# A change to a kernel

A Trainium2 kernel in raw Bass. Each change is traced through the code before it is run; then its result is given, and at the end why.

## The inputs

The reference program's inputs, by name, type and shape:

~~~text
dense_ctx: float32 [1024, 16]
ids: int32 [1024, 32]
tbl_0: float32 [125000, 64]
tbl_1: float32 [125000, 64]
tbl_2: float32 [125000, 64]
tbl_3: float32 [1250, 64]
tbl_4: float32 [1000, 64]
tbl_5: float32 [1000, 64]
tbl_6: float32 [12500, 64]
tbl_7: float32 [12500, 64]
tbl_8: float32 [1000, 64]
tbl_9: float32 [12500, 64]
tbl_10: float32 [1000, 64]
tbl_11: float32 [1250, 64]
tbl_12: float32 [12500, 64]
tbl_13: float32 [1250, 64]
tbl_14: float32 [1000, 64]
tbl_15: float32 [1250, 64]
tbl_16: float32 [1000, 64]
tbl_17: float32 [12500, 64]
tbl_18: float32 [12500, 64]
tbl_19: float32 [12500, 64]
tbl_20: float32 [12500, 64]
tbl_21: float32 [1250, 64]
tbl_22: float32 [1000, 64]
tbl_23: float32 [1000, 64]
tbl_24: float32 [1250, 64]
tbl_25: float32 [1000, 64]
tbl_26: float32 [1250, 64]
tbl_27: float32 [1000, 64]
tbl_28: float32 [1250, 64]
tbl_29: float32 [1250, 64]
tbl_30: float32 [1000, 64]
tbl_31: float32 [1000, 64]
W_top1: float32 [208, 512]
b_top1: float32 [512]
W_top2: float32 [512, 256]
b_top2: float32 [256]
W_top3: float32 [256, 1]
L0_rec_W0: float32 [128, 1024]
L0_rec_b0: float32 [128]
L0_rec_W1: float32 [128, 2048]
L0_rec_b1: float32 [128]
~~~

## The kernel

This version passes the check below.

~~~python
import numpy as np
import concourse.bass as bass
from concourse import mybir
from contextlib import ExitStack
F32 = mybir.dt.float32
I32 = mybir.dt.int32
ALU = mybir.AluOpType
ACT = mybir.ActivationFunctionType
AX = mybir.AxisListType
P = 128
BATCH, FIELDS, DIM, DENSE = 1024, 32, 64, 16
OUT = 128
HID = OUT // 2
QUADS = P // FIELDS
ROWS = 16
COLS = ROWS * DIM
BLOCKS = BATCH // ROWS
BANK = 512
HALVES = COLS // BANK
ROTS = FIELDS // QUADS
L0_FULL = ROTS // 2
LOW = ROTS // 2
LEFT = FIELDS // 2
HBLKS = HID // FIELDS
PAIR = 2
HALF = ROTS // PAIR
L0_STEPS = LOW // PAIR
L1_STEPS = HBLKS * HALF
STEPS = L0_STEPS + L1_STEPS
RING = 4
SPLIT = (0, 2, 4, 5, 6)
POOL_SPLIT = (0, 2, 4, 6)
DVE_SPLIT = 5
PARTS = 3
NS, NPS = len(SPLIT), len(POOL_SPLIT)
L1_ORDER = (1, 0, 3, 2, 5, 4, 7, 6)
F32R = mybir.dt.float32r
GROUP = 4
GROUPS = FIELDS // GROUP
AHEAD = 3
TILES = BATCH // P
TILE_BLOCKS = P // ROWS
assert GROUPS == TILE_BLOCKS and HBLKS == HALVES == PAIR
PITCH = BATCH * DIM + 1024
H1, H2 = 512, 256
C1, C2 = H1 // P, H2 // P
MN = BATCH // BANK
def l0_base(n):
    return L0_STEPS + (n - 1) * STEPS
def l1_base(n):
    return n * STEPS + 2 * L0_STEPS
def l1_used(n, k):
    return l1_base(n) + L1_ORDER.index(k) + 1
def is_past(n, m):
    return not isinstance(n, int) or n > m
def is_first(n):
    return not is_past(n, 0)
LAST = BLOCKS - 1
LAST_BASE = l1_base(LAST) - L0_STEPS
L1_SLOT = [l1_base(b) % RING for b in range(2)]
assert 2 * STEPS % RING == 0
def cin_mlp(nc, ids, dense_t, w0_first, w0_second, w0l_first, w0l_second, w1, b0, b1, w_top1, b_top1, w_top2, b_top2, w_top3,
            tables, y):
    ctx = ExitStack()
    with ctx:
        def sb(name, shape, dt=F32):
            return ctx.enter_context(nc.sbuf_tensor(name, shape, dt))
        def pb(name, shape):
            return ctx.enter_context(nc.psum_tensor(name, shape, F32))
        def sem(name):
            return ctx.enter_context(nc.semaphore(name))
        fields_dram = nc.dram_tensor("fields_dram", (2 * FIELDS, PITCH), F32).ap()
        idx_first = sb("idx_first", [P, FIELDS], I32)
        idx = [sb(f"idx{g}", [P, GROUP], I32) for g in range(GROUPS)]
        emb = sb("emb", [P, FIELDS, DIM])
        rot_low = [sb(f"rot_low{b}", [P, LOW, COLS]) for b in range(2)]
        rot_high = sb("rot_high", [P, ROTS - LOW, COLS])
        xrep = sb("xrep", [P, COLS])
        prod = [sb(f"prod{r}", [P, PAIR, COLS]) for r in range(RING)]
        relu = sb("relu", [P, 2, COLS])
        relu0, relu1 = relu[:, 0, :], relu[:, 1, :]
        zh = [sb(f"zh{u}", [P, PAIR, COLS], F32R) for u in range(PARTS)]
        zl = [sb(f"zl{u}", [P, PAIR, COLS], F32R) for u in range(PARTS)]
        left_x = sb("left_x", [P, BANK])
        left_y = sb("left_y", [P, BANK])
        left_z = sb("left_z", [P, BANK])
        left_parts = sb("left_parts", [P, BANK], F32R)
        w0_sb = sb("w0_sb", [P, LOW, OUT])
        w0b_sb = sb("w0b_sb", [P, LOW, OUT])
        w0l_sb = sb("w0l_sb", [P, HALVES, OUT])
        w0lb_sb = sb("w0lb_sb", [P, HALVES, OUT])
        w0l_parts = sb("w0l_parts", [P, HALVES, OUT], F32R)
        w1h = sb("w1h", [P, NS * PAIR, OUT], F32R)
        w1l = sb("w1l", [P, NS * PAIR, OUT], F32R)
        w1_sb = sb("w1_sb", [P, L1_STEPS * PAIR, OUT])
        b0_sb = sb("b0_sb", [P, 1])
        b1_sb = sb("b1_sb", [P, 1])
        wt1_sb = sb("wt1_sb", [P, 2, H1])
        bt1_sb = sb("bt1_sb", [P, C1])
        wt2_sb = sb("wt2_sb", [P, C1, H2])
        bt2_sb = sb("bt2_sb", [P, C2])
        wt3_sb = sb("wt3_sb", [P, C2])
        feat0 = sb("feat0", [P, BATCH])
        feat1 = sb("feat1", [P, BATCH])
        y_sb = sb("y_sb", [1, BATCH])
        h1_sb = [prod[c // PAIR][:, c % PAIR, :] for c in range(C1)]
        h2_sb = relu
        out0 = pb("out0", [P, COLS])
        out1 = pb("out1", [P, COLS])
        hrep = pb("hrep", [P, HBLKS, COLS])
        banks = [hrep[:, j // HALVES, (j % HALVES) * BANK:(j % HALVES + 1) * BANK] for j in range(4)] + \
                [out0[:, j * BANK:(j + 1) * BANK] for j in range(2)] + \
                [out1[:, j * BANK:(j + 1) * BANK] for j in range(2)]
        idx_first_loaded = sem("idx_first_loaded")
        idx_loaded = [sem(f"idx_loaded{g}") for g in range(GROUPS)]
        group_started = sem("group_started")
        gathered = [sem(f"gathered{g}") for g in range(GROUPS)]
        scratch_written = [sem(f"scratch_written{g}") for g in range(GROUPS)]
        xrep_loaded = sem("xrep_loaded")
        left_loaded = sem("left_loaded")
        rot_low_loaded = [[sem(f"rot_low_loaded{b}_{t}") for t in range(L0_STEPS)] for b in range(2)]
        rot_high_loaded = [sem(f"rot_high_loaded{t}") for t in range(L0_STEPS, HALF)]
        w0_loaded = sem("w0_loaded")
        w1_loaded = sem("w1_loaded")
        bias_loaded = sem("bias_loaded")
        top_loaded = sem("top_loaded")
        w0_folded = sem("w0_folded")
        w0l_rounded = sem("w0l_rounded")
        w0l_split = sem("w0l_split")
        w1_rounded = sem("w1_rounded")
        w1_split = sem("w1_split")
        zeroed = sem("zeroed")
        prod_made = sem("prod_made")
        prod_used = sem("prod_used")
        split_rounded = sem("split_rounded")
        pool_split_made = sem("pool_split_made")
        dve_split_made = sem("dve_split_made")
        left_made = sem("left_made")
        left_rounded = sem("left_rounded")
        left_split = sem("left_split")
        left_used = sem("left_used")
        relu0_made = sem("relu0_made")
        relu1_made = sem("relu1_made")
        hrep_made = sem("hrep_made")
        sum0_made = sem("sum0_made")
        sum1_made = sem("sum1_made")
        h1_done = sem("h1_done")
        h1_made = sem("h1_made")
        h2_done = sem("h2_done")
        h2_made = sem("h2_made")
        y_done = sem("y_done")
        y_made = sem("y_made")
        y_stored = sem("y_stored")
        block = ctx.enter_context(nc.Block())
        def split_made(n, k):
            if k == DVE_SPLIT:
                return dve_split_made, n + 1
            return pool_split_made, n * NPS + (POOL_SPLIT.index(k) + 1)
        def over_tiles(eng, period, end):
            full = TILES - 2
            with eng.Fori(0, full) as i:
                for v in range(TILE_BLOCKS):
                    period(i * TILE_BLOCKS + v, v, i + (1 + (v + AHEAD) // GROUPS))
            start = full * TILE_BLOCKS
            tail = start + TILE_BLOCKS - 1
            for n in range(start, tail):
                v = n % TILE_BLOCKS
                period(n, v, TILES - 1 if v + AHEAD < GROUPS else None)
            pairs = (end - tail) // 2
            with eng.Fori(0, pairs) as i:
                for u in range(2):
                    period(i * 2 + (tail + u), TILE_BLOCKS - 1 + u, None)
            for n in range(tail + 2 * pairs, end):
                period(n, n % TILE_BLOCKS, None)
        @block.gpsimd
        def _(pool):
            def gather(f, src, c):
                pool.indirect_dma_start(
                    out=emb[:, f, :], out_offset=None, in_=tables[f],
                    in_offset=bass.IndirectOffsetOnAxis(ap=src[:, c:c + 1], axis=0),
                ).then_inc(gathered[f // GROUP], 16)
            def load_idx(g, tile):
                pool.dma_start(idx[g][:, :], ids[bass.ds(tile * P, P), g * GROUP:(g + 1) * GROUP]
                               ).then_inc(idx_loaded[g], 16)
            def gather_group(g, tile):
                pool.wait_ge(idx_loaded[g], tile * 16)
                pool.sem_inc(group_started, 1)
                for c in range(GROUP):
                    gather(g * GROUP + c, idx[g], c)
            def split(n, k, slot):
                u = SPLIT.index(k)
                pool.wait_ge(split_rounded, n * NS + (u + 1))
                pool.tensor_tensor(zl[u % PARTS][:, :, :], prod[(slot + k) % RING][:, :, :],
                                   zh[u % PARTS][:, :, :].bitcast(F32), ALU.subtract).then_inc(pool_split_made, 1)
            def period(n, v, tile):
                slot = L1_SLOT[v % 2]
                split(n, POOL_SPLIT[0], slot)
                if tile is not None:
                    g = (v + AHEAD) % GROUPS
                    gather_group(g, tile)
                    if not (isinstance(tile, int) and g == GROUPS - 1):
                        after, tile_after = (g + 1) % GROUPS, tile + (g + 1) // GROUPS
                        pool.wait_ge(scratch_written[after], tile_after * 32)
                        load_idx(after, tile_after)
                for k in POOL_SPLIT[1:]:
                    split(n, k, slot)
            pool.wait_ge(idx_first_loaded, 16)
            for f in range(FIELDS):
                gather(f, idx_first, f)
            for g in range(AHEAD + 1):
                load_idx(g, 1)
            for g in range(AHEAD):
                pool.wait_ge(scratch_written[g], 32)
                gather_group(g, 1)
            pool.wait_ge(scratch_written[AHEAD], 32)
            over_tiles(pool, period, LAST)
            for k in POOL_SPLIT:
                split(LAST, k, LAST_BASE)
        @block.sync
        def _(sp):
            def write_scratch(t, g):
                sp.wait_ge(gathered[g], (t + 1) * (16 * GROUP))
                for c in range(2):
                    row = c * FIELDS + g * GROUP
                    sp.dma_start(
                        fields_dram[row:row + GROUP, bass.ds(t * (P * DIM), P * DIM)].rearrange(
                            "f (p d) -> p f d", d=DIM),
                        emb[:, g * GROUP:(g + 1) * GROUP, :]).then_inc(scratch_written[g], 16)
            def scratch_ready(n):
                for g in range(GROUPS):
                    sp.wait_ge(scratch_written[g], n * (32 // TILE_BLOCKS) + 32)
            def load_rotations(n, t, tile, loaded):
                for q in range(QUADS):
                    row = t * PAIR * QUADS + q
                    rows = fields_dram[row:row + FIELDS, bass.ds(n * COLS, COLS)]
                    both = bass.AP(tensor=rows.tensor, offset=rows.offset,
                                   ap=[[PITCH, FIELDS], [QUADS * PITCH, PAIR], [1, COLS]])
                    sp.dma_start(tile[q * FIELDS:(q + 1) * FIELDS, :, :], both).then_inc(loaded, 16)
            def load_l0(n, b, new_tile=False):
                cols = bass.ds(n * COLS, COLS)
                if not is_first(n):
                    sp.wait_ge(left_made, n)
                if new_tile:
                    scratch_ready(n)
                for tile, row in ((left_x, 0), (left_y, LEFT)):
                    for q in range(QUADS):
                        sp.dma_start(tile[q * FIELDS:(q + 1) * FIELDS, :],
                                     fields_dram[row:row + LEFT, cols].rearrange("i (h c) -> h i c", h=HALVES)
                                     ).then_inc(left_loaded, 16)
                if not is_first(n):
                    sp.wait_ge(prod_made, l0_base(n - 1) + L0_STEPS if is_past(n, 1) else L0_STEPS)
                for q in range(QUADS):
                    sp.dma_start(xrep[q * FIELDS:(q + 1) * FIELDS, :], fields_dram[0:FIELDS, cols]
                                 ).then_inc(xrep_loaded, 16)
                for t in range(L0_STEPS):
                    if is_past(n, 1):
                        sp.wait_ge(prod_made, l1_base(n - 2) + (HALF + t + 1))
                    load_rotations(n, t, rot_low[b][:, t * PAIR:(t + 1) * PAIR, :], rot_low_loaded[b][t])
            def load_high(n):
                for t in range(L0_STEPS, HALF):
                    if not is_first(n):
                        sp.wait_ge(prod_made, l1_base(n - 1) + (HALF + t + 1))
                    at = (t - L0_STEPS) * PAIR
                    load_rotations(n, t, rot_high[:, at:at + PAIR, :], rot_high_loaded[t - L0_STEPS])
            def period(n, v, tile):
                load_l0(n + 2, v % 2, new_tile=v == TILE_BLOCKS - 2)
                load_high(n + 1)
                if tile is not None:
                    write_scratch(tile, (v + AHEAD) % GROUPS)
            sp.dma_start(idx_first[:, :], ids[0:P, :]).then_inc(idx_first_loaded, 16)
            for g in range(GROUPS):
                write_scratch(0, g)
            for n in range(2):
                load_l0(n, n, new_tile=n == 0)
            load_high(0)
            for g in range(AHEAD):
                write_scratch(1, g)
            over_tiles(sp, period, LAST - 1)
            load_high(LAST)
            sp.wait_ge(y_made, MN)
            sp.dma_start(y.rearrange("b o -> o b"), y_sb[0:1, :]).then_inc(y_stored, 16)
            sp.wait_ge(y_stored, 16)
        @block.scalar
        def _(act):
            act.dma_start(w0_sb[:, :, :], w0_first).then_inc(w0_loaded, 16)
            act.dma_start(w0b_sb[:, :, :], w0_second).then_inc(w0_loaded, 16)
            act.dma_start(w0l_sb[:, :, :], w0l_first).then_inc(w0_loaded, 16)
            act.dma_start(w0lb_sb[:, :, :], w0l_second).then_inc(w0_loaded, 16)
            act.dma_start(b0_sb[:, :], b0).then_inc(bias_loaded, 16)
            act.dma_start(b1_sb[:, :], b1).then_inc(bias_loaded, 16)
            act.dma_start(w1_sb[:, :, :], w1).then_inc(w1_loaded, 16)
            act.wait_ge(zeroed, 1)
            act.dma_start(feat0[0:DENSE, :], dense_t).then_inc(top_loaded, 16)
            act.dma_start(wt1_sb[:, :, :], w_top1).then_inc(top_loaded, 16)
            act.dma_start(bt1_sb[:, :], b_top1).then_inc(top_loaded, 16)
            act.dma_start(wt2_sb[:, :, :], w_top2).then_inc(top_loaded, 16)
            act.dma_start(bt2_sb[:, :], b_top2).then_inc(top_loaded, 16)
            act.dma_start(wt3_sb[:, :], w_top3).then_inc(top_loaded, 16)
            def finish_l0(n):
                act.wait_ge(left_used, n + 1)
                if not is_first(n):
                    act.wait_ge(sum0_made, n)
                act.activation(relu0[HID:P, :], out0[HID:P, :], ACT.Relu,
                               bias=b0_sb[HID:P, :]).then_inc(relu0_made, 1)
            def replicate_h(n, j):
                if not is_first(n):
                    act.wait_ge(prod_made, l1_base(n - 1) + (j + 1) * HALF)
                for q in range(QUADS):
                    h = slice(j * FIELDS, (j + 1) * FIELDS)
                    act.activation(hrep[q * FIELDS:(q + 1) * FIELDS, j, :], out0[h, :], ACT.Relu,
                                   bias=b0_sb[h, :]).then_inc(hrep_made, 1)
            def finish_l1(n, base=None):
                base = l1_base(n) if base is None else base
                act.wait_ge(prod_used, base + L1_STEPS)
                if not is_first(n):
                    act.wait_ge(sum1_made, n)
                act.activation(relu1[:, :], out1[:, :], ACT.Relu, bias=b1_sb[:, :]).then_inc(relu1_made, 1)
            def round_left(n):
                act.wait_ge(left_made, n + 1)
                if not is_first(n):
                    act.wait_ge(left_used, n)
                act.activation(left_parts[:, :], left_z[:, :], ACT.Copy).then_inc(left_rounded, 1)
            def round_split(n, k, slot, base=None):
                base = l1_base(n) if base is None else base
                u = SPLIT.index(k)
                act.wait_ge(prod_made, base + (k + 1))
                if u >= PARTS:
                    act.wait_ge(prod_used, base + (L1_ORDER.index(SPLIT[u - PARTS]) + 1))
                elif not is_first(n):
                    before = max(w for w in range(NS) if w % PARTS == u)
                    act.wait_ge(prod_used, l1_used(n - 1, SPLIT[before]))
                act.activation(zh[u % PARTS][:, :, :], prod[(slot + k) % RING][:, :, :],
                               ACT.Copy).then_inc(split_rounded, 1)
            def period(n, b):
                round_left(n + 1)
                if not is_first(n):
                    finish_l1(n - 1)
                for k in SPLIT:
                    if k < HALF:
                        round_split(n, k, L1_SLOT[b])
                finish_l0(n + 1)
                replicate_h(n + 1, 0)
                for k in SPLIT:
                    if k >= HALF:
                        round_split(n, k, L1_SLOT[b])
                replicate_h(n + 1, 1)
            act.wait_ge(w0_folded, 4)
            act.activation(w0l_parts[:, :, :], w0l_sb[:, :, :], ACT.Copy).then_inc(w0l_rounded, 1)
            act.wait_ge(w1_loaded, 16)
            for u in range(NS):
                act.activation(w1h[:, u * PAIR:(u + 1) * PAIR, :],
                               w1_sb[:, SPLIT[u] * PAIR:(SPLIT[u] + 1) * PAIR, :], ACT.Copy).then_inc(w1_rounded, 1)
            act.wait_ge(bias_loaded, 32)
            round_left(0)
            finish_l0(0)
            replicate_h(0, 0)
            replicate_h(0, 1)
            for n in range(3):
                period(n, n % 2)
            with act.Fori(1, BLOCKS // 2 - 1) as i:
                period(i * 2 + 1, 1)
                period(i * 2 + 2, 0)
            finish_l1(LAST - 1)
            for u in range(NS):
                round_split(LAST, SPLIT[u], LAST_BASE, LAST_BASE)
            finish_l1(LAST, LAST_BASE)
            act.wait_ge(top_loaded, 96)
            for j in range(C1 * MN):
                c, half = j // MN, j % MN
                act.wait_ge(h1_done, j + 1)
                act.activation(h1_sb[c][:, half * BANK:(half + 1) * BANK], banks[j], ACT.Relu,
                               bias=bt1_sb[:, c:c + 1]).then_inc(h1_made, 1)
            for j in range(C2 * MN):
                c, half = j // MN, j % MN
                act.wait_ge(h2_done, j + 1)
                act.activation(h2_sb[:, c, half * BANK:(half + 1) * BANK], banks[j], ACT.Relu,
                               bias=bt2_sb[:, c:c + 1]).then_inc(h2_made, 1)
            for half in range(MN):
                act.wait_ge(y_done, half + 1)
                act.activation(y_sb[0:1, half * BANK:(half + 1) * BANK], banks[C2 * MN + half][0:1, :],
                               ACT.Copy).then_inc(y_made, 1)
        @block.vector
        def _(dve):
            nc.vector.memset(feat0[:, :], 0.0).then_inc(zeroed, 1)
            dve.wait_ge(w0_loaded, 64)
            for rows, k in ((slice(FIELDS, HID), slice(0, 1)), (slice(HID, P), slice(0, 1)), (slice(0, P), slice(1, LOW))):
                nc.vector.tensor_tensor(w0_sb[rows, k, :], w0_sb[rows, k, :], w0b_sb[rows, k, :],
                                        ALU.add).then_inc(w0_folded, 1)
            nc.vector.tensor_tensor(w0l_sb[:, :, :], w0l_sb[:, :, :], w0lb_sb[:, :, :], ALU.add).then_inc(w0_folded, 1)
            dve.wait_ge(w0l_rounded, 1)
            for q in (1, 3):
                rows = slice(q * FIELDS, (q + 1) * FIELDS)
                nc.vector.tensor_tensor(w0l_parts[rows, :, :], w0l_sb[rows, :, :],
                                        w0l_parts[rows, :, :].bitcast(F32), ALU.subtract).then_inc(w0l_split, 1)
            for u in range(NS):
                dve.wait_ge(w1_rounded, u + 1)
                nc.vector.tensor_tensor(w1l[:, u * PAIR:(u + 1) * PAIR, :],
                                        w1_sb[:, SPLIT[u] * PAIR:(SPLIT[u] + 1) * PAIR, :],
                                        w1h[:, u * PAIR:(u + 1) * PAIR, :].bitcast(F32),
                                        ALU.subtract).then_inc(w1_split, 1)
            def twice(ap):
                return ap.unsqueeze(1).broadcast_to([P, PAIR, COLS])
            def product(slot, in0, in1):
                nc.vector.tensor_tensor(prod[slot % RING][:, :, :], in0, in1, ALU.mult).then_inc(prod_made, 1)
            def wait_l1_freed(n, k):
                if k in SPLIT:
                    dve.wait_ge(*split_made(n, k))
                else:
                    dve.wait_ge(prod_used, l1_used(n, k))
            def products_l0(n, b, slot, nth, before=None):
                dve.wait_ge(left_loaded, (n + 1) * (2 * 16 * QUADS))
                if not is_first(n):
                    dve.wait_ge(left_split, n)
                nc.vector.tensor_tensor(left_z[:, :], left_x[:, :], left_y[:, :], ALU.mult).then_inc(left_made, 1)
                dve.wait_ge(xrep_loaded, (n + 1) * (16 * QUADS))
                for t in range(L0_STEPS):
                    dve.wait_ge(rot_low_loaded[b][t], nth * (16 * QUADS))
                    if before is not None:
                        wait_l1_freed(before, L1_STEPS - RING + t)
                    product(slot + t, twice(xrep[:, :]), rot_low[b][:, t * PAIR:(t + 1) * PAIR, :])
                    if t == 0:
                        dve.wait_ge(left_rounded, n + 1)
                        nc.vector.tensor_tensor(left_parts[HID:P, :], left_z[HID:P, :],
                                                left_parts[HID:P, :].bitcast(F32), ALU.subtract).then_inc(left_split, 1)
            def split(n, slot):
                u = SPLIT.index(DVE_SPLIT)
                dve.wait_ge(split_rounded, n * NS + (u + 1))
                nc.vector.tensor_tensor(zl[u % PARTS][:, :, :], prod[(slot + DVE_SPLIT) % RING][:, :, :],
                                        zh[u % PARTS][:, :, :].bitcast(F32), ALU.subtract).then_inc(dve_split_made, 1)
            def products_l1(n, b, slot, base, l0_steps=L0_STEPS):
                for k in range(L1_STEPS):
                    j, t = k // HALF, k % HALF
                    if t == 0:
                        dve.wait_ge(hrep_made, n * (HBLKS * QUADS) + (j + 1) * QUADS)
                    if j == 0 and t >= L0_STEPS:
                        dve.wait_ge(rot_high_loaded[t - L0_STEPS], (n + 1) * (16 * QUADS))
                    if k >= RING:
                        if k - RING in SPLIT:
                            dve.wait_ge(*split_made(n, k - RING))
                        else:
                            dve.wait_ge(prod_used, base + (L1_ORDER.index(k - RING) + 1))
                    elif k >= RING - l0_steps:
                        dve.wait_ge(prod_used, base + (k - RING + 1))
                    elif is_first(n):
                        dve.wait_ge(prod_used, base + (k - RING + 1))
                    else:
                        wait_l1_freed(n - 1, L1_STEPS - RING + l0_steps + k)
                    tiles, at = (rot_low[b], t) if t < L0_STEPS else (rot_high, t - L0_STEPS)
                    product(slot + k, twice(hrep[:, j, :]), tiles[:, at * PAIR:(at + 1) * PAIR, :])
                    if k == DVE_SPLIT + 1:
                        split(n, slot)
                    if k == 2 and not is_first(n):
                        sum_l1(n - 1)
            def sum_l0(n):
                dve.wait_ge(relu0_made, n + 1)
                nc.vector.tensor_reduce(feat0[HID:P, bass.ds(n * ROWS, ROWS)],
                                        relu0[HID:P, :].rearrange("p (r d) -> p r d", d=DIM),
                                        AX.X, ALU.add).then_inc(sum0_made, 1)
            def sum_l1(n):
                dve.wait_ge(relu1_made, n + 1)
                nc.vector.tensor_reduce(feat1[:, bass.ds(n * ROWS, ROWS)],
                                        relu1[:, :].rearrange("p (r d) -> p r d", d=DIM),
                                        AX.X, ALU.add).then_inc(sum1_made, 1)
            def period(n, b, nth_next):
                products_l0(n + 1, 1 - b, L1_SLOT[b] - L0_STEPS, nth_next, None if is_first(n) else n - 1)
                sum_l0(n)
                products_l1(n, b, L1_SLOT[b], l1_base(n))
            products_l0(0, 0, 0, 1)
            period(0, 0, 1)
            with dve.Fori(0, BLOCKS // 2 - 1) as i:
                period(i * 2 + 1, 1, i + 2)
                period(i * 2 + 2, 0, i + 2)
            sum_l0(LAST)
            products_l1(LAST, LAST % 2, LAST_BASE, LAST_BASE, 0)
            sum_l1(LAST)
        @block.tensor
        def _(pe):
            def step(slot, s, w, out, start, stop):
                pe.wait_ge(prod_made, s + 1)
                for j in range(PAIR):
                    for half in range(HALVES):
                        c = slice(half * BANK, (half + 1) * BANK)
                        mm = nc.tensor.matmul(out[:, c], w[:, j, :], prod[slot % RING][:, j, c],
                                              start=start and j == 0, stop=stop and j == PAIR - 1)
                mm.then_inc(prod_used, 1)
            def matmuls_l0(n, s, slot):
                if not is_first(n):
                    pe.wait_ge(relu0_made, n)
                    pe.wait_ge(hrep_made, n * (HBLKS * QUADS))
                for t in range(L0_STEPS):
                    step(slot + t, s + t, w0_sb[:, t * PAIR:(t + 1) * PAIR, :], out0, t == 0, False)
                pe.wait_ge(left_split, n + 1)
                for half in range(HALVES):
                    mm = nc.tensor.matmul(out0[:, half * BANK:(half + 1) * BANK], w0l_parts[:, half, :],
                                          left_parts[:, :], start=False, stop=True)
                mm.then_inc(left_used, 1)
            def matmuls_l1(n, s, slot):
                if not is_first(n):
                    pe.wait_ge(relu1_made, n)
                for at, k in enumerate(L1_ORDER):
                    start, stop = at == 0, at == L1_STEPS - 1
                    if k not in SPLIT:
                        step(slot + k, s + k, w1_sb[:, k * PAIR:(k + 1) * PAIR, :], out1, start, stop)
                        continue
                    u = SPLIT.index(k)
                    pe.wait_ge(*split_made(n, k))
                    for j in range(PAIR):
                        for part, (w, z) in enumerate(((w1h, zh[u % PARTS]), (w1l, zh[u % PARTS]), (w1h, zl[u % PARTS]))):
                            for half in range(HALVES):
                                c = slice(half * BANK, (half + 1) * BANK)
                                mm = nc.tensor.matmul(out1[:, c], w[:, u * PAIR + j, :], z[:, j, c],
                                                      start=start and j == 0 and part == 0,
                                                      stop=stop and j == PAIR - 1 and part == 2)
                    mm.then_inc(prod_used, 1)
            def period(n, b):
                matmuls_l0(n + 1, l0_base(n + 1), L1_SLOT[b] - L0_STEPS)
                matmuls_l1(n, l1_base(n), L1_SLOT[b])
            pe.wait_ge(w0_folded, 4)
            pe.wait_ge(w0l_split, 2)
            matmuls_l0(0, 0, 0)
            pe.wait_ge(w1_split, NS)
            period(0, 0)
            with pe.Fori(0, BLOCKS // 2 - 1) as i:
                period(i * 2 + 1, 1)
                period(i * 2 + 2, 0)
            matmuls_l1(LAST, LAST_BASE, LAST_BASE)
            pe.wait_ge(top_loaded, 96)
            pe.wait_ge(sum0_made, BLOCKS)
            pe.wait_ge(sum1_made, BLOCKS)
            for c in range(C1):
                for half in range(MN):
                    cols = slice(half * BANK, (half + 1) * BANK)
                    for k, feat in enumerate((feat0, feat1)):
                        mm = nc.tensor.matmul(banks[c * MN + half], wt1_sb[:, k, c * P:(c + 1) * P], feat[:, cols],
                                              start=k == 0, stop=k == 1)
                    mm.then_inc(h1_done, 1)
            pe.wait_ge(h1_made, C1 * MN)
            for c in range(C2):
                for half in range(MN):
                    cols = slice(half * BANK, (half + 1) * BANK)
                    for k in range(C1):
                        mm = nc.tensor.matmul(banks[c * MN + half], wt2_sb[:, k, c * P:(c + 1) * P],
                                              h1_sb[k][:, cols], start=k == 0, stop=k == C1 - 1)
                    mm.then_inc(h2_done, 1)
            pe.wait_ge(h2_made, C2 * MN)
            for half in range(MN):
                cols = slice(half * BANK, (half + 1) * BANK)
                for k in range(C2):
                    mm = nc.tensor.matmul(banks[C2 * MN + half][0:1, :], wt3_sb[:, k:k + 1], h2_sb[:, k, cols],
                                          start=k == 0, stop=k == C2 - 1)
                mm.then_inc(y_done, 1)
def lay_out(inputs):
    a = {name: np.asarray(v) for name, v in inputs.items()}
    i = np.arange(FIELDS)
    w0 = a["L0_rec_W0"].reshape(OUT, FIELDS, FIELDS)
    w1 = a["L0_rec_W1"].reshape(OUT, HID, FIELDS)
    first = np.stack([w0[:, i, (i + r) % FIELDS].T for r in range(LEFT + 1)])
    second = np.stack([w0[:, (i + r) % FIELDS, i].T for r in range(LEFT + 1)])
    w1r = np.stack([np.stack([w1[:, j * FIELDS + i, (i + r) % FIELDS].T for j in range(HBLKS)])
                    for r in range(FIELDS)])
    full = lambda w: w[:LEFT].reshape(LOW, P, OUT).transpose(1, 0, 2)
    def left(w):
        t = np.zeros((QUADS, HALVES, LEFT, HALVES, OUT), w.dtype)
        for half in range(HALVES):
            t[:, half, :, half, :] = w[LEFT, :LEFT]
        return t.reshape(P, HALVES, OUT)
    top1 = a["W_top1"]
    pad = np.zeros((HID - DENSE, H1), top1.dtype)
    tile0 = np.concatenate([top1[HID + OUT:], pad, top1[:HID]])
    return {
        "ids": a["ids"], "dense_t": a["dense_ctx"].T,
        "w0_first": full(first), "w0_second": full(second),
        "w0l_first": left(first), "w0l_second": left(second),
        "w1": w1r.reshape(ROTS, QUADS, HBLKS, FIELDS, OUT).transpose(1, 3, 2, 0, 4).reshape(P, L1_STEPS * PAIR, OUT),
        "b0": a["L0_rec_b0"].reshape(P, 1), "b1": a["L0_rec_b1"].reshape(P, 1),
        "w_top1": np.stack([tile0, top1[HID:HID + OUT]], axis=1),
        "b_top1": a["b_top1"].reshape(C1, P).T,
        "w_top2": a["W_top2"].reshape(C1, P, H2).transpose(1, 0, 2),
        "b_top2": a["b_top2"].reshape(C2, P).T,
        "w_top3": a["W_top3"].reshape(C2, P).T,
        **{f"tbl_{f}": a[f"tbl_{f}"] for f in range(FIELDS)},
    }
def kernel(**inputs):
    import concourse.bacc as bacc
    from concourse.bass_utils import run_bass_kernel_spmd
    nc = bacc.Bacc("TRN2", target_bir_lowering=False, num_devices=1)
    arrays, aps = {}, {}
    for name, a in lay_out(inputs).items():
        a = np.ascontiguousarray(a)
        arrays[f"in_{name}"] = a
        aps[name] = nc.dram_tensor(f"in_{name}", a.shape, mybir.dt.from_np(a.dtype), kind="ExternalInput").ap()
    y = nc.dram_tensor("out_y", (BATCH, 1), F32, kind="ExternalOutput").ap()
    tables = [aps.pop(f"tbl_{f}") for f in range(FIELDS)]
    cin_mlp(nc, tables=tables, y=y, **aps)
    r = run_bass_kernel_spmd(nc, [arrays], core_ids=[0])
    return r.results[0]["out_y"]
~~~

## The check

Each version is built for the chip and then run in the instruction-level simulator with its race detector on. The run must end, and the outputs must be finite and agree with the reference within bounds. A version can fail by a data race, a semaphore race, a deadlock, NaN or inf, wrong values, a read of memory that it has not written, or a refusal by the build. The simulator fills memory that was never written with NaN and refuses most reads of bytes that still belong to an earlier tile. The race detector takes semaphore waits and drains, with what follows from them, as order. Queue order serves between TensorE's matmuls and transposes, except in the row-tile case below; on another engine it does not order a compute instruction's write after an earlier compute instruction's read, whatever the distance. It also counts as data races, when nothing orders them, two engines on one PSUM bank and 32-partition quadrant, reads included; two matmuls from different row tiles of one tiling mode into one bank and quadrant; and two Pool instructions in which different Q7 cores both read or both write the same 16 partitions, the cores being counted from each operand's start partition. A wait on an engine's compute instruction covers its earlier compute instructions. Most reads of SBUF or PSUM bytes last written under another tensor's name are refused, padding included.

## Change 1, to the kernel above

~~~diff
--- before.py
+++ after.py
@@ -28,12 +28,12 @@
 L1_STEPS = HBLKS * HALF
 STEPS = L0_STEPS + L1_STEPS
 RING = 4
-SPLIT = (0, 2, 4, 5, 6)
-POOL_SPLIT = (0, 2, 4, 6)
+SPLIT = (0, 2, 4, 5, 7)
+POOL_SPLIT = (0, 2, 4, 7)
 DVE_SPLIT = 5
 PARTS = 3
 NS, NPS = len(SPLIT), len(POOL_SPLIT)
-L1_ORDER = (1, 0, 3, 2, 5, 4, 7, 6)
+L1_ORDER = (1, 3, 0, 2, 6, 4, 5, 7)
 F32R = mybir.dt.float32r
 GROUP = 4
 GROUPS = FIELDS // GROUP
@@ -194,7 +194,6 @@
                                    zh[u % PARTS][:, :, :].bitcast(F32), ALU.subtract).then_inc(pool_split_made, 1)
             def period(n, v, tile):
                 slot = L1_SLOT[v % 2]
-                split(n, POOL_SPLIT[0], slot)
                 if tile is not None:
                     g = (v + AHEAD) % GROUPS
                     gather_group(g, tile)
@@ -202,7 +201,7 @@
                         after, tile_after = (g + 1) % GROUPS, tile + (g + 1) // GROUPS
                         pool.wait_ge(scratch_written[after], tile_after * 32)
                         load_idx(after, tile_after)
-                for k in POOL_SPLIT[1:]:
+                for k in POOL_SPLIT:
                     split(n, k, slot)
             pool.wait_ge(idx_first_loaded, 16)
             for f in range(FIELDS):
@@ -332,17 +331,17 @@
                 act.activation(zh[u % PARTS][:, :, :], prod[(slot + k) % RING][:, :, :],
                                ACT.Copy).then_inc(split_rounded, 1)
             def period(n, b):
+                slot = L1_SLOT[b]
                 round_left(n + 1)
+                round_split(n, SPLIT[0], slot)
                 if not is_first(n):
                     finish_l1(n - 1)
-                for k in SPLIT:
-                    if k < HALF:
-                        round_split(n, k, L1_SLOT[b])
+                round_split(n, SPLIT[1], slot)
+                replicate_h(n + 1, 0)
+                round_split(n, SPLIT[2], slot)
+                round_split(n, SPLIT[3], slot)
                 finish_l0(n + 1)
-                replicate_h(n + 1, 0)
-                for k in SPLIT:
-                    if k >= HALF:
-                        round_split(n, k, L1_SLOT[b])
+                round_split(n, SPLIT[4], slot)
                 replicate_h(n + 1, 1)
             act.wait_ge(w0_folded, 4)
             act.activation(w0l_parts[:, :, :], w0l_sb[:, :, :], ACT.Copy).then_inc(w0l_rounded, 1)
@@ -447,9 +446,9 @@
                         wait_l1_freed(n - 1, L1_STEPS - RING + l0_steps + k)
                     tiles, at = (rot_low[b], t) if t < L0_STEPS else (rot_high, t - L0_STEPS)
                     product(slot + k, twice(hrep[:, j, :]), tiles[:, at * PAIR:(at + 1) * PAIR, :])
-                    if k == DVE_SPLIT + 1:
+                    if k == L1_STEPS - 1:
                         split(n, slot)
-                    if k == 2 and not is_first(n):
+                    if k == 5 and not is_first(n):
                         sum_l1(n - 1)
             def sum_l0(n):
                 dve.wait_ge(relu0_made, n + 1)
~~~

### Trace

1. The hunks in order.
 - Constants: `SPLIT` becomes (0,2,4,5,7), `POOL_SPLIT` becomes (0,2,4,7), and `L1_ORDER` becomes (1,3,0,2,6,4,5,7). This touches the indices of `zh`, `zl`, `w1h`, `w1l` and counts for `prod_used` and `pool_split_made`.
 - Pool `period`: the split of step 0 moves behind `gather_group` and `load_idx`.
 - Pool loop: it now runs over all of `POOL_SPLIT`.
 - ACT `period`: `round_split` 0 comes before `finish_l1(n - 1)`, and `replicate_h(n + 1, 0)` comes before `finish_l0(n + 1)`. Touched: `zh`, `relu0`, `relu1`, `hrep`, `out0`.
 - DVE `products_l1`: the split of step 5 runs after k=7, and `sum_l1` after k=5.

2. Constants: ROTS=8, HALF=4, L0_STEPS=2, L1_STEPS=8, STEPS=10, RING=4. Thus `l1_base(n)` = 10n+4 and `l0_base(n)` = 10n-8. NS=5 and NPS=4 are unchanged, so no shape grows. Weights follow `SPLIT[u]` in both `w1h` and `w1l`, and unsplit steps 1, 3, 6 read `w1_sb`. The start flag falls at position 0 (k=1) and the stop flag at position 7 (k=7), where `part == 2` closes the group. The arithmetic is still consistent.

3. Is the DVE ring still safe within a block? Product 4 waits for the Pool split of 0, product 5 for `prod_used` >= base+1 (step 1 at position 0), product 6 for the Pool split of 2, and product 7 for base+2 (step 3 at position 1). Each wait names the last reader of its slot: for the split steps, Pool read `prod` after waiting on ACT's rounding. The DVE split of 5 after product 7 reads slot+5. Product 6 uses slot+6 and product 7 uses slot+7, so slot+5 is intact.

4. Across blocks: `products_l0(n+1)` with before=n-1 waits for steps 4 (Pool) and 5 (DVE), and products 0 and 1 wait for 6 (`l1_used` = base+5) and 7 (Pool count 4n). Products 2 and 3 wait for `prod_used` >= base-1 and base, which are the two L0 steps of block n+1. In the LAST call `l0_steps` is 0 and k=0..3 wait for steps 4..7. All slots are covered.

5. Are `zh` and `zl` reused too early? Rounding 5 (u=3) waits for step 0 at base+3. Rounding 7 (u=4) waits for step 2 at base+4. In the next block, u=0 waits for the previous 5 (position 6), u=1 for the previous 7 (position 7), and u=2 for the previous 4. Each `zl` write waits for the matching `split_rounded`, so it inherits these waits.

6. Can the new orders deadlock? In block 0, PE takes 1, then 3, both freely made. Step 0 needs rounding 0 and the Pool split, and step 2 the same. Product 6 needs Pool split 2. ACT's replicate needs product 3, which precedes all of that. Rounding 4 needs product 4, which needs Pool split 0. Rounding 5 needs PE position 2, then the DVE split needs product 7, which needs PE position 1. Rounding 7 needs PE position 3. There is no cycle.

7. Does the moved Pool split hold up the gathers or the reverse? At n=0, g=3 and tile is 1; `gather_group` waits `idx_loaded[3]` >= 16, issued in the prologue, then `scratch_written[4]` >= 32 from tile 0. At v=7 (n=7) it waits `scratch_written[3]` >= 64, written by SP's period 0. SP's period 0 needs only products of block 0, which Pool's earlier splits released. There is no cycle here either.

8. `sum_l1(n-1)` after k=5 waits `relu1_made` >= n. ACT gives it in `finish_l1(n-1)`, behind rounding 0 of block n, which needs product 0 and old uses. Product 5 waits on PE step 1 of block n, which itself waits `relu1_made`. That order resolves. ACT's next write of `relu1` waits `sum1_made`.

9. Now `replicate_h(n + 1, 0)`. It reads `out0[h, :]` for rows 0-31. PE writes those rows last in `matmuls_l0(n+1)`: after the two steps come `pe.wait_ge(left_split, n + 1)` (with the callee's n) and `nc.tensor.matmul(out0[...], w0l_parts..., left_parts, start=False, stop=True)`, then `left_used`. The only wait on that count for the current block was `act.wait_ge(left_used, n + 1)` in `finish_l0`. The call now comes after the read. Does another wait replace it?

10. ACT period 0 by hand. `round_left(1)` waits `left_made` >= 2 and `left_used` >= 1, which is block 0's. `round_split(0,0)` waits `prod_made` >= 5. `round_split(0,2)` waits `prod_made` >= 7. `replicate_h(1,0)` waits `prod_made` >= l1_base(0)+4 = 8 and reads `out0` for block 1. Covering block 1's left matmuls would need `left_used` >= 2, which none of these asks.

11. Is it implied through DVE? Product 3 of block 0, count 8, was made after `prod_used` >= 4. Count 4 is incremented by the second step of L0(1), before the left matmuls. DVE's other waits up to there are on `left_rounded`, `hrep_made`, `relu0_made` and loads; none comes from a later PE instruction. `left_split` goes from DVE to PE and gives no return edge. So PE's left matmuls for block 1 and ACT's read are unordered.

12. A middle trip, n=3: the wait is `prod_made` >= 38, and product 3 waited `prod_used` >= 34, the second step of L0(4). `finish_l1(2)` asks `prod_used` >= 32, before even L0(4). Roundings 0 and 2 ask old counts. The gap recurs in every period up to the last call, n=62. Both accesses touch `out0`'s banks in quadrant 0, the bytes themselves included, and the Trainium skill's PSUM page says the hardware does not arbitrate between TensorE and ScalarE on one bank and quadrant.

13. `replicate_h(n+1, 1)` stays behind `finish_l0(n + 1)` and is ordered. The prologue keeps `finish_l0(0)` first. The fault is confined to j=0.

14. Weighing: steps 3 to 8 close the ring, buffer and cycle questions. Step 11 leaves a PE write to `out0` and an ACT read of it with no wait between, from ACT's first period on. Values could be wrong or right depending on timing, but the missing order is present on every schedule. The forecast is a data race on `out0`.

Verdict before the run: it fails with a data race (chance of passing: 3 in 100).

### Result

The version failed with a data race.

~~~text
PsumBankConflict: PSUM bank conflict (core 0): Activation READ(out0) and the earlier PE WRITE(out0) both use PSUM bank 0, partitions 0-31, and nothing orders them: the earlier instruction is PE instruction #19 and engine Activation is only synchronized with PE instructions through #18.
Prior Instruction I-3034 :  PE Matmult wait:S[left_split]>=2 out=[dt.float32@out0_set:[[1024, 128], [1, 512]]] in=[dt.float32r@left_parts_set:[[512, 128], [1, 512]], dt.float32r@w0l_parts_set:[[256, 128], [1, 128]]] start_tensor_calc=False stop_tensor_calc=True tile_size=(128, 128) tile_position=(0, 0) 
Current Instruction I-2450 : ACT Activation wait:S[prod_made]>=8 out=[dt.float32@hrep_set:[[2048, 32], [1, 1024]]] in=[dt.float32@out0_set:[[1024, 32], [1, 1024]], dt.float32@b0_sb_set:[[1, 32], [1, 1]], 1, 0] func=ActivationFunctionType.Relu  update:S[hrep_made]++1
~~~

## Trying a fix

Steps 9 to 11 found this fault. PE #19, waiting `left_split` >= 2, is block 1's first left matmul into `out0`, bank 0; the ACT read waiting `prod_made` >= 8 is `replicate_h(1, 0)`, synchronized only through #18. `replicate_h` needs its own `left_used` wait.

~~~diff
--- before.py
+++ after.py
@@ -303,4 +303,5 @@
                                bias=b0_sb[HID:P, :]).then_inc(relu0_made, 1)
             def replicate_h(n, j):
+                act.wait_ge(left_used, n + 1)
                 if not is_first(n):
                     act.wait_ge(prod_made, l1_base(n - 1) + (j + 1) * HALF)
~~~

For block n + 1 the wait asks `left_used` >= n + 2, which covers both left matmuls, and the moved calls stay where the change put them. PE gives that count before L1 of block n; it needs `left_split` from DVE, after `round_left(n + 1)`, and `relu0_made` and `hrep_made` from the previous ACT period, so no cycle forms. The recounted ring, `zh`, `zl` and `relu1` waits hold; a second fault hidden behind the first is the remaining risk. Chance of passing: 93 in 100.

The patched version passed the check.

The pass confirms that the wait orders the read behind both left matmuls and that no second fault shows in the check; the patched version was not run on a chip. It cures the fault and keeps every moved call. What it gives up is the overlap of `replicate_h(n + 1, 0)` with the left matmuls, which was the race. For j=1 the wait repeats the one in `finish_l0`.

## Why change 1 failed

The deciding rule, from the check's list and the PSUM page, is that PE and ACT on one bank and 32-partition quadrant need an order. Before the change, `finish_l0(n + 1)` stood ahead of `replicate_h(n + 1, 0)` on ACT, and its wait on `left_used` protected both calls. A chip is exposed too: an overlap raises `PSUM_COLLISION` and can return wrong data, and a read that comes earlier misses the left term. Whether the timing gives either was not run.

The trace in hindsight. The trace's forecast of a data race on `out0` was right; steps 10 and 11 decided it.

Step 7 is false at "SP's period 0 needs only products of block 0". Its `load_l0(2)` also waits for `left_made` >= 2 and `prod_made` >= 4, which block 1's left product and L0 products give, and `write_scratch(1, 3)` waits for `gathered[3]` >= 128, from Pool's own gathers. No deadlock follows, since the patched version passed. Step 11's list of DVE's other waits leaves out `w0l_rounded` and `w1_rounded`, which ACT gives, and `left_split`, which DVE gives itself; none comes from a later PE instruction, so its conclusion holds.

That pass also settles for the checker the questions of steps 3 to 8 on ring slots, `zh` and `zl` reuse, and deadlock.

To carry over. When a call is moved ahead of another call on the same engine, look for waits inside the skipped call that also protected the moved one, and recount whether the waits that still stand ahead of it, with what follows from them, reach the last conflicting access. Here that access is the second left matmul into `out0`.
